# A change to a kernel

A Trainium2 kernel in raw Bass. Each change is traced through the code before it is run; then its result is given, and at the end why.

## The inputs

From the reference program:

~~~python
kernel_name = 'mk_decoder_postln_d1_seqx_r4_542f23'
~~~

The reference program's inputs, by name, type and shape:

~~~text
x: float32 [8, 512, 256]
ctx_1024: float32 [8, 512, 256]
L0_attn_Wqkv: float32 [256, 768]
L0_attn_Wout: float32 [256, 256]
L0_xattn_w_q: float32 [256, 256]
L0_xattn_b_q: float32 [256]
L0_xattn_w_k: float32 [256, 256]
L0_xattn_b_k: float32 [256]
L0_xattn_w_v: float32 [256, 256]
L0_xattn_b_v: float32 [256]
L0_xattn_w_o: float32 [256, 256]
L0_xattn_b_o: float32 [256]
L0_ffn_gate_w: float32 [8, 256]
L0_ffn_we_gate: float32 [8, 256, 256]
L0_ffn_we_up: float32 [8, 256, 256]
L0_ffn_we_down: float32 [8, 256, 256]
L0_ffn_ws_gate: float32 [512, 256]
L0_ffn_ws_up: float32 [512, 256]
L0_ffn_ws_down: float32 [256, 512]
~~~

## The kernel

This version passes the check below. Parts that the changes do not touch are left out, as marked.

~~~python
import concourse.bass as bass
from concourse import mybir
from contextlib import ExitStack
from dataclasses import dataclass, field
import numpy as np
F32 = mybir.dt.float32
F32R = mybir.dt.float32r
ALU = mybir.AluOpType
ACT = mybir.ActivationFunctionType
AX = mybir.AxisListType
P = 128
B, T, D = 8, 512, 256
H, HD = 16, 16
TT = T // P
FC = D // P
HG = 4
NG = H // HG
HM = H // FC
NSC, RING = 3, 4
# ... lines 20 to 25 left out
NMAX = H * TT
# ... lines 27 to 29 left out
HI, LO = 0, 1
# ... lines 31 to 33 left out
FIRST, SECOND = 0, 1
SELF, CROSS = 0, 1
LAG = 2
TASKS = {
# ... lines 38 to 74 left out
C6 = {
    0: [("ck", 0, 7)], 1: [("nm1", 1, 6), ("ot1", 0, 5)], 2: [("ot1", 1, 5), ("cq", 1, 7)],
    3: [("ot1", 2, 5), ("ck", 1, 7)], 4: [("ot1", 3, 5), ("cv", 0, 7)], 5: [("nm1", 2, 6), ("cv", 1, 7)], 7: [("nt1", 0, 5)],
    8: [("nt1", 1, 5)], 9: [("nm1", 3, 6), ("w1", 0, 5)], 10: [("w1", 1, 5)], 11: [("ln1", 0, 5)], 12: [("ln1", 1, 5)],
# ... lines 79 to 88 stand in the diff
       "ot0": TT, "ot1": TT, "nm0": NG, "nm1": NG, "x": 1, "c": 1}
SPLIT = ("q", "k", "ck", "cq", "xt", "nt0", "nt1", "nm0", "nm1", "x", "c")
# ... lines 91 to 95 left out
class Half:
# ... lines 97 to 132 left out
    def owners(self):
# ... lines 134 to 138 left out
    def base(self):
# ... lines 140 to 147 left out
    return kind in PER and kind not in ("x", "c")
def job_at(kind):
    return NM_AT if kind in ("nm0", "nm1") else JOB_AT
# ... lines 151 to 157 left out
        before = (CROSS, b - 3) if exists(b - 3) else (SELF, b - 1)
    else:
        before = (SELF, b + LAG) if exists(b + LAG) else (CROSS, b - 1)
# ... lines 161 to 167 left out
def first(k, before=None):
# ... lines 169 to 172 left out
def second(k, before=None):
# ... lines 174 to 181 left out
    own.table = {**own.table, 11: [("x", 0, 1)], 15: [("q", 0, 1)]}
# ... lines 183 to 192 left out
def behind_loop():
    s7, c4, c5, c6, c7 = (SELF, B - 1), (CROSS, B - 4), (CROSS, B - 3), (CROSS, B - 2), (CROSS, B - 1)
    seventh = first(B - 1, second(B - 2))
    seventh.table = {**seventh.table, **shifted(S7, B - 1)}
# ... lines 197 to 203 left out
    post = Half("post", shifted(TASKS[FIRST], B + 2), last, None, None, c7, c6, c7, result={14: B - 1})
    return [seventh, fifth, sixth, last, post]
def upto(kind, b, n):
    return b * PER[kind] + n + 1
def upto_x1b(b):
    return b * (TT + 1) + TT
def wait_alone(eng, s, value, met, least):
    value = value if isinstance(value, int) else eng.snap(eng.to_reg(value))
# ... lines 212 to 219 stand in the diff
        def sem(name):
            return ctx.enter_context(nc.semaphore(name))
        stage = sb("stage", [P, FC, SLOTS, T], F32R)
        nf = sb("nf", [P, 2, FC, T], F32R)
# ... lines 224 to 227 left out
        xg = sb("xg", [P, 2, FC, T], F32R)
        qk = sb("qk", [P, 2, H // 2, T], F32R)
        on = sb("on", [P, TT, D])
        res = sb("res", [P, TT, D])
# ... lines 232 to 238 stand in the diff
        xin = sb("xin", [P, TT, D])
        rot = res[:, :, :].rearrange("p (a u) d -> p a (u d)", a=2)
# ... lines 241 to 252 left out
        mhalf = sb("mhalf", [P, TT, 1])
        eps = sb("eps", [P, TT, 1])
# ... lines 255 to 262 stand in the diff
        consts_dma = sem("consts_dma")
        in_sem = {n: sem(f"{n}_in") for n in ("x", "c", "xin")}
        job_done = {k: sem(f"{k}_done") for k in PER if k not in ("x", "c")}
        read = {k: sem(f"{k}_read") for k in job_done}
        hi_done = {k: sem(f"{k}_hi") for k in SPLIT}
        lo_done = {k: sem(f"{k}_lo") if k in ("q", "k", "x", "c") else read[k] for k in SPLIT}
        sin_done = {k: sem(f"{k}_sin") for k in ("q", "k")}
        roped = {k: sem(f"{k}_roped") for k in ("q", "k")}
        self_out = [sem(f"self_out{m}") for m in range(FC)]
        cross_out = [sem(f"cross_out{m}") for m in range(FC)]
        stack_in = [[sem(f"stack_in{a}{g}") for g in range(NG)] for a in range(2)]
        smax_done, max_done, st_done, exp_done, pv_done, oev_done = (
# ... lines 275 to 288 left out
        def bank(slot):
            return ps_ring[:, slot, :]
        def is_ahead(b):
            return isinstance(b, int) and b >= B
# ... lines 293 to 308 left out
        def _(sp):
# ... lines 310 to 324 left out
            def stack(inst, before, g):
# ... lines 326 to 328 left out
                if before:
                    free = before[1] * NMAX + 4 * TT * (g + 1)
                    free = free if isinstance(free, int) else sp.snap(sp.to_reg(free))
# ... lines 332 to 346 left out
            shares = slots_x.rearrange("g p t d -> (g p t) d").rearrange("(k p a) d -> k p a d", k=B, p=P)
            def load_ahead(n):
                if n == 0:
                    sp.wait_ge(lo_done["c"], upto("c", B - 1, 0))
# ... lines 351 to 356 stand in the diff
                        sp.wait_ge(x2_out, AHEAD * 16)
                    if n == 2:
                        sp.wait_ge(roped["k"], upto("k", B - 1, 1))
                        sp.wait_ge(roped["q"], upto("q", B - 1, 1))
                    if n == 3:
                        sp.wait_ge(x1b_done, upto_x1b(B - 1))
                        sp.wait_ge(job_done["xt"], upto("xt", B - 1, 1))
                    sp.dma_start(rows_ahead(n - 1), x2_rows[n - 1, :, :, :]).then_inc(in_sem["xin"], 16)
# ... lines 365 to 425 left out
        def _(pool):
            nc.gpsimd.memset(ident[:, :], 0.0).then_inc(consts, 1)
            pool.wait_ge(consts, 1)
            nc.gpsimd.affine_select(out=ident[:, :], in_=ident[:, :], compare_op=ALU.not_equal, fill=1.0,
                                    base=0, pattern=[[-1, P]], channel_multiplier=1).then_inc(consts, 1)
# ... lines 431 to 440 left out
            def split_lo(kind, b, n, out, value, high):
                pool.wait_ge(hi_done[kind], upto(kind, b, n))
                nc.gpsimd.tensor_tensor(out, value, high.bitcast(F32), ALU.subtract).then_inc(lo_done[kind], 1)
            def half(h):
                for s in range(STEPS):
# ... lines 446 to 449 left out
                    for kind, n, b in h.table.get(s, []):
# ... lines 451 to 460 left out
                        if kind in ("qf", "kf"):
                            c = 0 if kind == "qf" else 1
# ... lines 463 to 469 stand in the diff
                            split_lo("c", b, 0, cf[:, LO, :, :], raw[:, :, :], cf[:, HI, :, :])
                        if kind in ("w0", "w1"):
# ... lines 472 to 497 left out
        def _(act):
# ... lines 499 to 515 left out
            def split_hi(kind, b, n, out, value, bias=None):
                if kind in job_done and kind not in ("q", "k"):
                    act.wait_ge(job_done[kind], upto(kind, b, n))
                if bias is None:
                    ins = nc.scalar.activation(out, value, ACT.Copy)
                else:
                    ins = nc.scalar.activation(out, value, ACT.Identity, bias=bias)
                ins.then_inc(hi_done[kind], 1)
# ... lines 524 to 541 left out
            def task(kind, n, b, slot):
# ... lines 543 to 550 left out
                if kind in ("v", "cv"):
                    a = SELF if kind == "v" else CROSS
                    room = values_room((a, b))
                    held = b - 2 if isinstance(b, int) and room != 2 and values_room((a, b - 1)) == 2 else b - 1
                    if exists(held) and room != 2:
                        act.wait_ge(pv_done[a], held * STEPS + STEPS)
                    act.wait_ge(job_done[kind], upto(kind, b, n))
                    nc.scalar.activation(va[:, room, 2 * n:2 * n + 2, :, 0:HD],
                                         bank(slot).rearrange("p (t h d) -> p t h d", t=2, h=H),
                                         ACT.Copy).then_inc(read[kind], 1)
                if kind == "x":
                    act.wait_ge(in_sem["x"], b * 16 + 16)
# ... lines 563 to 572 stand in the diff
                    split_hi("c", b, 0, cf[:, HI, :, :], raw[:, :, :])
                if kind in ("ln0", "ln1"):
# ... lines 575 to 608 left out
            def half(h):
                if h.name == "own0":
                    act.wait_ge(w_ready, 3)
                for s in range(STEPS):
# ... lines 613 to 627 left out
                    for j in range(HG):
# ... lines 629 to 632 left out
                        if h.cur:
                            a, b = h.cur
                            act.wait_ge(st_done[a], b * NMAX + HG * s + j + 1)
# ... lines 636 to 640 left out
                            nc.scalar.activation(prob[:, s % 2, j, :], ps_sc[:, score_bank(h.cur, HG * s + j), :],
                                                 ACT.Exp, scale=HD ** -0.5).then_inc(exp_done[a], 1)
                    if s == 0 and h.tail:
                        head_outputs(h.tail, h.older, NG - 1)
# ... lines 645 to 650 stand in the diff
            def weights_lo(of, at):
                dve.wait_ge(w_hi, at)
                nc.vector.tensor_tensor(w[:, LO, :, of], staged_self[:, :, of], w[:, HI, :, of].bitcast(F32),
                                        ALU.subtract).then_inc(w_ready, 1)
            weights_lo(QK, 2)
            def split_lo(kind, b, n, out, high, value, bias=None):
                dve.wait_ge(hi_done[kind], upto(kind, b, n))
                if bias is None:
                    ins = nc.vector.tensor_tensor(out, value, high.bitcast(F32), ALU.subtract)
                else:
                    ins = nc.vector.scalar_tensor_tensor(out=out, in0=value, scalar=bias, in1=high.bitcast(F32),
                                                         op0=ALU.add, op1=ALU.subtract)
                ins.then_inc(read[kind], 1)
# ... lines 664 to 779 left out
        def _(pe):
# ... lines 781 to 783 left out
            def products(out, pairs):
                parts = [(a, b) for a, b in ((HI, HI), (HI, LO), (LO, HI))]
                for n, (l, r) in enumerate(pairs):
                    for k, (a, b) in enumerate(parts):
                        ins = nc.tensor.matmul(out, l(a), r(b), start=(n == 0 and k == 0),
                                               stop=(n == len(pairs) - 1 and k == len(parts) - 1))
                return ins
            def free(user):
                if user and user[0] == "max":
                    (a, b), n = user[1:]
                    pe.wait_ge(max_done[a], b * NMAX + n + 1)
                elif user:
                    kind, n, b = user
                    pe.wait_ge(read[kind], upto(kind, b, n))
# ... lines 798 to 869 left out
            def head_outputs(inst, before, s):
# ... lines 871 to 875 left out
                if c == 0:
                    if g:
                        pe.wait_ge(oev_done[a], b * NG + g)
                    elif before:
                        pe.wait_ge(oev_done[before[0]], before[1] * NG + NG)
                for j in range(HG):
                    ins = nc.tensor.matmul(ps_out[32 * j:32 * j + 32, :], va[:, values_room(inst), c, HG * g + j, :],
# ... lines 883 to 888 stand in the diff
                if h.name == "own2":
                    pe.wait_ge(consts, 11)
                owners, slots = (h.before.owners() if h.before else [None] * RING), h.slots
# ... lines 892 to 896 left out
                for s in range(STEPS):
                    turn = h.maxima(s)
                    for j in range(HG):
# ... lines 900 to 907 left out
                            inst, n = turn[j]
                            scores_max(inst, n, take(("max", inst, n), ("max", inst[0], n)))
# ... lines 910 to 915 stand in the diff
EXPERTS = list(range(NE, NE + NSHARED)) + list(range(NE))
NX = len(EXPERTS)
I = 256
IC = I // P
CAP = -(-5 * B * T * 2 // (4 * NE))
PLACES = NE * CAP
CH = 256
CT = CH // P
NCH = CAP // CH
# ... lines 925 to 930 left out
SELECTED = 16
CHOSEN = 19
TOKENS = B * T
ROW_W, ROW_N = D, D + NE
# ... lines 935 to 941 stand in the diff
MARGIN = 4
# ... lines 943 to 946 left out
ROOMS = {"we": [3, 2, 3, FC, I], "x2f": [B, 2, FC, T], "weraw": [2, 3, FC, I]}
# ... lines 948 to 977 stand in the diff
        ym = sb("ym", [P, MARGIN, TT, D])
# ... lines 979 to 988 left out
        sel = sb("sel", [P, TT + 1, NE], BF16)
        carry = sb("carry", [P, 1, NE])
        xs = sb("xs", [P, NCH, CT, ROW])
        cw = sb("cw", [P, KEPT, CT, 1])
# ... lines 993 to 1018 stand in the diff
        xs_in = [sem(f"xs_in{c}") for c in range(NCH)]
        picked = sem("picked")
        added = [sem(f"added{c}") for c in range(NCH)]
        even_in = [sem(f"even_in{s}") for s in range(3)]
        both_done, total_done, moments_done, rstd_done, norm_done = (
            sem("both_done"), sem("total_done"), sem("moments_done"), sem("rstd2d"), sem("norm_done"))
        out_done = sem("out_done")
        TURNS, NJ = (B - AHEAD) * FC, len(JOBS)
# ... lines 1027 to 1031 left out
        def by_pairs(eng, count, body, unit=1):
# ... lines 1033 to 1052 left out
        def out_of_job(j, pair):
            return 2 * j + pair + 1 + (CT * CHUNKS if j >= LATE else 0)
# ... lines 1055 to 1061 stand in the diff
                return None
            n = e + 1 + NSHARED
            par = (j // NCH + 1) % 2
            return n, par, (kk + 1 if par else kk + 2) + 1
        even_rows = sums[0:TOKENS, :].rearrange("(i t p) d -> i p t d", t=TT, p=P)
        odd_rows = x2[0:TOKENS, :].rearrange("(i t p) d -> i p t d", t=TT, p=P)
        @block.sync
        def _(sp):
            def load_block(i):
# ... lines 1071 to 1084 stand in the diff
                    sp.wait_ge(scattered[i % HELD], PER_BLOCK * (i // HELD + 1))
                    if i + HELD == B - 1:
                        sp.wait_ge(x2_out, B * 16)
                    load_block(i + HELD)
                sp.wait_ge(ym_done, out_of_job(i, 1))
                sp.dma_start(even_rows[i], ym[:, i % MARGIN, :, :]).then_inc(sums_out[i % MARGIN], 16)
                if i < 3:
                    sp.wait_ge(w_lo, i + 2)
                    load_weights(i + 3, EXPERTS[i + 3])
            def load_chunk(g, c):
                sp.dma_start(xs[:, c, :, :], slots_x[g]).then_inc(xs_in[c], 16)
            for i in range(B - HELD, B):
                sp.wait_ge(scattered[i % HELD], PER_BLOCK * (i // HELD + 1))
            for g in range(NCH - 1):
                load_chunk(g, g)
            def chunk(kk, j):
# ... lines 1101 to 1112 stand in the diff
                sp.dma_start(total(n), even_rows[JOBS[B + n][0]]).then_inc(even_in[n // 3], 16)
            def load_odd(n):
                sp.dma_start(xin[:, n % HELD, :, 0:D], odd_rows[JOBS[B + n][0]]).then_inc(x_in[n % HELD], 16)
            for c in range(NCH):
                sp.wait_ge(added[c], 16 * CT * (NE - 1))
            sp.wait_ge(dn_done, of_chunk(CHUNKS - NCH - 1))
            for n in range(6):
                load_even(n)
            for c in range(NCH):
                sp.wait_ge(added[c], 16 * CT * NE)
# ... lines 1123 to 1134 left out
                sp.wait_ge(norm_done, TT * (n + 1))
                sp.dma_start(out[JOBS[B + n][0], :, :, :], total(n)).then_inc(out_done, 16)
# ... lines 1137 to 1155 stand in the diff
                if i < AHEAD:
                    pool.wait_ge(x_in[q], 16)
                pool.wait_ge(step_done, (i + 1) * ROUTE_STEPS)
# ... lines 1159 to 1162 left out
                            None, bounds_check=PLACES - 1, oob_is_err=False).then_inc(scattered[q], 16)
            def add(kk, j):
# ... lines 1165 to 1173 stand in the diff
                        ys[:, c, t, :], None, bounds_check=TOKENS + CAP - 1, oob_is_err=True, compute_op=ALU.add) \
                        .then_inc(added[c], 16)
# ... lines 1176 to 1178 left out
            def both(n):
                pool.wait_ge(even_in[n // 3], 16 * (2 if n // 3 == 2 else 3))
                pool.wait_ge(x_in[n % HELD], in_of_odd(n))
                nc.gpsimd.tensor_tensor(total(n), total(n), xin[:, n % HELD, :, 0:D], ALU.add).then_inc(both_done, 1)
            for n in range(2):
                both(n)
            for n in range(B):
# ... lines 1186 to 1196 left out
                pool.wait_ge(rstd_done, 4 * n + 3)
                nc.gpsimd.tensor_tensor(shift[:, q, :, :], shift[:, q, :, :], rstd[:, q, :, :], ALU.mult) \
# ... lines 1199 to 1206 stand in the diff
                                     wraw[:, par, :, :, :].rearrange("p a f i -> p (a f i)"),
                                     ACT.Copy).then_inc(w_hi, 1)
            def x_hi(i, f):
                act.wait_ge(xt_done, (i - AHEAD) * FC + f + 1)
                nc.scalar.activation(xf[:, i, HI, f, :], ps_t[:, 0, :], ACT.Copy).then_inc(xhi_done, 1)
            def table(function, i):
                nc.scalar.activation(warm[:, int(function == ACT.Exp), i:i + 1], eps[:, 0, :], function)
            def scores(i):
                act.wait_ge(shift_done, i + 1)
                nc.scalar.activation(r32[:, 1, :, :], r32[:, 0, :, :], ACT.Exp).then_inc(exp_done, 1)
# ... lines 1217 to 1223 left out
            def h_hi(j, c):
                act.wait_ge(h_done, of_job(j, c))
                if c == 0:
                    if j in (LATE, LATE + 1):
                        act.wait_ge(dn_done, of_chunk(CHUNKS - 2 + j - LATE))
                    elif j >= 2:
                        act.wait_ge(dn_done, of_job(j - 2, 1))
                nc.scalar.activation(hf[:, j % 2, HI, c, :], h[:, c, :], ACT.Copy).then_inc(hhi_done, 1)
            def keep(j):
                for pair in range(2):
# ... lines 1234 to 1236 left out
                    nc.scalar.activation(ym[:, j % MARGIN, 2 * pair:2 * pair + 2, :].rearrange("p t d -> p (t d)"),
                                         ps_dn[:, pair, :], ACT.Copy).then_inc(ym_done, 1)
            def keep_logits(i):
                act.wait_ge(products_done, i + 1)
# ... lines 1241 to 1249 stand in the diff
                if AHEAD <= i + 1 < B:
                    x_hi(i + 1, 0)
# ... lines 1252 to 1261 stand in the diff
                    scores(i + 1)
                    table(ACT.Silu, i + 1)
# ... lines 1264 to 1327 left out
            for n in range(6, B):
                norm(n)
# ... lines 1330 to 1341 stand in the diff
                                        ALU.subtract).then_inc(w_lo, 1)
            def x_lo(i, f):
                dve.wait_ge(xhi_done, (i - AHEAD) * FC + f + 1)
# ... lines 1345 to 1351 stand in the diff
            one, two = (choice[:, c, :, :] for c in range(2))
            number, first_place = (idx[:, c, :, :] for c in range(2))
            def wide(a):
                return a.to_broadcast([P, TT, NE])
            def make_step(i, done):
                def step(ins):
                    done[0] += 1
                    ins.then_inc(step_done, 1)
                    dve.wait_ge(step_done, i * ROUTE_STEPS + done[0])
                return step
            def choose(i):
                done = [0]
                step = make_step(i, done)
# ... lines 1365 to 1378 left out
                step(v.tensor_tensor(eq, rest, wide(top2), ALU.is_equal))
                step(v.tensor_tensor(cand, eq, number, ALU.mult))
                step(v.tensor_reduce(j2, cand, axis=AX.X, op=ALU.min))
# ... lines 1382 to 1387 stand in the diff
                assert done[0] == CHOSEN, done
            def take_counts(i):
                step = make_step(i, [CHOSEN])
                dve.wait_ge(cnt_done, i + 1)
                step(v.tensor_tensor(pos, counts[:, 0:TT, :], carry[:, :, :].to_broadcast([P, TT, NE]), ALU.add))
                v.tensor_tensor(carry[:, :, :], carry[:, :, :], counts[:, TT:TT + 1, :], ALU.add).then_inc(ready, 1)
            def place(i):
                q, done = i % HELD, [CHOSEN + 1]
                step = make_step(i, done)
# ... lines 1397 to 1412 left out
            def product(j, c):
                dve.wait_ge(silu_done, of_job(j, c))
                dve.wait_ge(gu_done, gu_of_job(j, 2 * c + 1))
                if j == LATE:
                    dve.wait_ge(hlo_done, of_chunk(CHUNKS - 2 + c))
                elif j:
                    dve.wait_ge(hlo_done, of_job(j - 1, c))
                nc.vector.tensor_tensor(h[:, c, :], ps_gu[:, 2 * c + 1, :], sg[:, c, :], ALU.mult).then_inc(h_done, 1)
            def h_lo(j, c):
                dve.wait_ge(hhi_done, of_job(j, c))
                nc.vector.tensor_tensor(hf[:, j % 2, LO, c, :], h[:, c, :], hf[:, j % 2, HI, c, :].bitcast(F32),
                                        ALU.subtract).then_inc(hlo_done, 1)
            choose(0)
# ... lines 1426 to 1439 stand in the diff
                    choose(i + 1)
            for j in range(B, LATE):
# ... lines 1442 to 1444 left out
            def pick(g, c, e):
                after(dve, added[c], 16 * CT * e)
                dve.wait_ge(xs_in[c], 16 * (e + 1))
                if is_chunk(g - 1):
                    dve.wait_ge(picked, PICKS * g)
# ... lines 1450 to 1501 left out
            for j in range(LATE, NJ):
                for c in range(IC):
                    product(j, c)
                    h_lo(j, c)
                    if (j, c) in MOMENTS_AT:
                        moments(MOMENTS_AT[j, c])
# ... lines 1508 to 1514 stand in the diff
                    for k, (a, b) in enumerate(parts):
                        ins = nc.tensor.matmul(o, l(a), r(b), start=(n == 0 and k == 0),
                                               stop=(n == len(pairs) - 1 and k == len(parts) - 1))
                return ins
            def turn(i, f):
                if f == 0:
                    pe.wait_ge(x_in[i % HELD], 16 * (i // HELD + 1))
# ... lines 1522 to 1526 left out
            def count(i):
                pe.wait_ge(step_done, i * ROUTE_STEPS + SELECTED)
                nc.tensor.matmul(counts[:, :, :], before[:, :], sel[:, :, :], start=True, stop=False)
                for d in range(1, TT + 1):
                    ins = nc.tensor.matmul(counts[:, d:, :], ones[:, :], sel[:, 0:TT + 1 - d, :], start=False,
                                           stop=(d == TT))
                ins.then_inc(cnt_done, 1)
            def gate_or_up(j, c, kind):
                i, n = JOBS[j]
                read = h_done if kind else silu_done
                if j == LATE:
                    pe.wait_ge(read, of_chunk(CHUNKS - 2 + c))
                elif j:
                    pe.wait_ge(read, of_job(j - 1, c))
                products(ps_gu[:, 2 * c + kind, :],
                         [(lambda a, f=f: weights[n][:, a, kind, f, P * c:P * c + P], lambda b, f=f: xf[:, i, b, f, :])
                          for f in range(FC)]).then_inc(gu_done, 1)
            def gate_up(j, c):
                for kind in range(2):
                    gate_or_up(j, c, kind)
            def down_pair(j, pair):
                i, n = JOBS[j]
                if pair == 0:
                    pe.wait_ge(hlo_done, of_job(j, IC - 1))
                if j == LATE:
                    pe.wait_ge(ym_done, out_of_chunk(CHUNKS - 2 + pair, CT - 1))
                elif j > B + MARGIN:
                    pe.wait_ge(total_done, 2 * (j - 1 - B) + pair + 1)
                elif j:
                    pe.wait_ge(ym_done, out_of_job(j - 1, pair))
                for half in range(2):
                    t = P * (2 * pair + half)
                    ins = products(ps_dn[:, pair, D * half:D * half + D],
                                   [(lambda a, c=c: hf[:, j % 2, a, c, t:t + P], lambda b, c=c: weights[n][:, b, 2, c, :])
                                    for c in range(IC)])
                ins.then_inc(dn_done, 1)
            def down(j):
                for pair in range(2):
                    down_pair(j, pair)
            def score(i):
                after(pe, xlo_done, (i - AHEAD) * FC + FC)
                products(ps_t[0:NE, 0, :], [(lambda a, f=f: wg[:, a, f, :], lambda b, f=f: xf[:, i, b, f, :])
                                            for f in range(FC)]).then_inc(products_done, 1)
            def turn_logits(i):
                pe.wait_ge(kept_done, i + 1)
                after(pe, ready, i + 2)
# ... lines 1573 to 1600 stand in the diff
                    pe.wait_ge(xlo_done, TURNS + g - 1)
                else:
                    pe.wait_ge(xlo_done, TURNS)
                    pe.wait_ge(ready, B + 2)
# ... lines 1605 to 1608 left out
                ins.then_inc(xt_done, 1)
# ... lines 1610 to 1647 left out
            for j in range(LATE + 1, NJ):
                for c in range(IC):
                    gate_up(j, c)
                down(j - 1)
# ... lines 1652 to 1667 stand in the diff
        return np.ascontiguousarray(a.reshape(a.shape[0], TT, P, D).transpose(0, 2, 1, 3))
    def by_feature(a):
        return np.ascontiguousarray(a.transpose(0, 2, 1).reshape(a.shape[0], FC, P, T).transpose(0, 2, 1, 3))
# ... lines 1671 to 1681 left out
    down = np.concatenate([f["L0_ffn_we_down"].transpose(0, 2, 1), shared(f["L0_ffn_ws_down"].T)])
    w_moe = np.ascontiguousarray(np.stack([gate, up, down], axis=1).reshape(NX, 3, FC, P, I).transpose(0, 3, 1, 2, 4))
# ... lines 1684 to 1696 left out
def kernel(**inputs):
# ... lines 1698 to 1703 left out
    scratch = {n: nc.dram_tensor(n, s, F32, kind="Internal").ap() for n, s in SCRATCH.items()}
# ... lines 1705 to 1708 left out
~~~

## The check

Each version is built for the chip and then run in the instruction-level simulator with its race detector on. The run must end, and the outputs must be finite and agree with the reference within bounds. A version can fail by a data race, a semaphore race, a deadlock, NaN or inf, wrong values, a read of memory that it has not written, or a refusal by the build. The simulator fills memory that was never written with NaN and refuses most reads of bytes that still belong to an earlier tile.

## Change 1, to the kernel above

~~~diff
--- before.py
+++ after.py
@@ -79,10 +79,11 @@
     13: [("nm1", 0, 7)], 14: [("x1b", 0, 7)],
 }
 AHEAD = 3
+GATE = B + 3
 C7 = {
-    0: [("c", 0, B)], 1: [("nm1", 1, 7), ("ot1", 0, 6)], 2: [("ot1", 1, 6)], 3: [("ot1", 2, 6)], 4: [("ot1", 3, 6)],
-    5: [("nm1", 2, 7), ("c", 0, B + 1)], 6: [("xt", 0, B), ("c", 0, B + 2)], 7: [("nt1", 0, 6)], 8: [("nt1", 1, 6)],
-    9: [("nm1", 3, 7), ("w1", 0, 6)], 10: [("w1", 1, 6)], 11: [("xt", 1, B), ("ln1", 0, 6)], 12: [("xt", 0, B + 1), ("ln1", 1, 6)],
+    0: [("c", 0, B)], 1: [("nm1", 1, 7), ("ot1", 0, 6)], 2: [("ot1", 1, 6)], 3: [("ot1", 2, 6)], 4: [("ot1", 3, 6), ("c", 0, B + 1)],
+    5: [("nm1", 2, 7)], 6: [("nt1", 0, 6)], 7: [("nt1", 1, 6)], 8: [("w1", 0, 6), ("c", 0, B + 2)],
+    9: [("nm1", 3, 7), ("w1", 1, 6), ("c", 0, B + 3)], 10: [("xt", 0, B), ("ln1", 0, 6)], 11: [("xt", 1, B), ("ln1", 1, 6)], 12: [("xt", 0, B + 1)],
     13: [("xt", 1, B + 1)], 14: [("xt", 0, B + 2), ("x1b", 0, 8)], 15: [("xt", 1, B + 2)],
 }
 PER = {"q": 2, "k": 2, "v": 2, "ck": 2, "cv": 2, "xt": 2, "cq": 2, "nt0": 2, "nt1": 2, "w0": 2, "w1": 2,
@@ -212,8 +213,11 @@
     eng.wait_ge(met, least)
     eng.wait_ge(s, value)
 def attention_phase(nc, x, xT, cT, w_att, tables, b_cols, bo_rows, x2, hbm_self, hbm_cross, slots_x, sums,
-                    w_first, x2_out, rooms):
+                    w_first, w_gate, index, numbers, x2_out, rooms, banks, held, made):
     expert_rooms, block_rooms, raw_rooms = rooms
+    ident, wg, wgraw, idx, tok, spare, by_expert = held
+    gu_done, products_done, kept_done, logits_done = made
+    ps_gu, _, ps_t = banks
     with ExitStack() as ctx:
         def sb(name, shape, dt=F32):
             return ctx.enter_context(nc.sbuf_tensor(name, shape, dt))
@@ -232,7 +236,6 @@
         raw = sb("raw", [P, FC, T])
         cosq = sb("cosq", [P, 2, T])
         w = sb("w", [P, 2, FC, NW], F32R)
-        ident = sb("ident", [P, P])
         trig = sb("trig", [P, 2, T])
         bcol = sb("bcol", [P, 3, FC])
         bo = sb("bo", [P, D])
@@ -255,8 +258,8 @@
         zeros = sb("zeros", [P, ROW])
         one = sb("one", [P, 1])
         ps_sc = ctx.enter_context(nc.psum_tensor("ps_sc", [P, NSC, T], F32))
+        ps_out = ctx.enter_context(nc.psum_tensor("ps_out", [P, T], F32))
         ps_ring = ctx.enter_context(nc.psum_tensor("ps_ring", [P, RING, T], F32))
-        ps_out = ctx.enter_context(nc.psum_tensor("ps_out", [P, T], F32))
         x2_rows = x2[0:B * T, :].rearrange("(i t p) d -> i p t d", t=TT, p=P)
         raw_w = [sem("raw_w0"), sem("raw_w1")]
         w_hi, w_ready, consts = sem("w_hi"), sem("w_ready"), sem("consts")
@@ -351,6 +354,10 @@
                     sp.wait_ge(lo_done["k"], upto("k", B - 1, 1))
                     sp.wait_ge(lo_done["q"], upto("q", B - 1, 1))
                     sp.dma_start(raw_rooms[:, 0, :, :, :], w_first).then_inc(in_sem["c"], 16)
+                    sp.dma_start(wgraw[:, :, :], w_gate).then_inc(in_sem["c"], 16)
+                    sp.dma_start(idx[:, :, :, :], index).then_inc(in_sem["c"], 16)
+                    sp.dma_start(tok[:, :, :], numbers[:, 0:TT, :]).then_inc(in_sem["c"], 16)
+                    sp.dma_start(spare[:, :, :, :].rearrange("p c t o -> p (c t) o"), numbers[:, TT:, :]).then_inc(in_sem["c"], 16)
                 else:
                     if n == 1:
                         sp.wait_ge(read["w0"], upto("w0", B - 1, 1))
@@ -463,7 +470,9 @@
                             split_lo(kind[0], b, n, stage[:, n, 2 * c + LO, :], cosq[:, c, :], stage[:, n, 2 * c, :])
                         if kind == "x":
                             split_lo("x", b, 0, xf[:, LO, :, :], raw[:, :, :], xf[:, HI, :, :])
-                        if kind == "c" and is_ahead(b):
+                        if kind == "c" and is_ahead(b) and b == GATE:
+                            split_lo("c", b, 0, wg[:, LO, :, :], wgraw[:, :, :], wg[:, HI, :, :])
+                        elif kind == "c" and is_ahead(b):
                             split_lo("c", b, 0, expert_rooms[:, 0, LO, b - B, :, :], raw_rooms[:, 0, b - B, :, :],
                                      expert_rooms[:, 0, HI, b - B, :, :])
                         elif kind == "c":
@@ -563,10 +572,13 @@
                     wait_done(act, job_done["v"], "v", b - 1, 1)
                     split_hi("x", b, 0, xf[:, HI, :, :], raw[:, :, :])
                 if kind == "c" and is_ahead(b):
-                    act.wait_ge(in_sem["c"], B * 16 + 16)
+                    act.wait_ge(in_sem["c"], B * 16 + 16 * 5)
                     for m in range(FC):
                         act.wait_ge(cross_out[m], B * 16)
-                    split_hi("c", b, 0, expert_rooms[:, 0, HI, b - B, :, :], raw_rooms[:, 0, b - B, :, :])
+                    if b == GATE:
+                        split_hi("c", b, 0, wg[:, HI, :, :], wgraw[:, :, :])
+                    else:
+                        split_hi("c", b, 0, expert_rooms[:, 0, HI, b - B, :, :], raw_rooms[:, 0, b - B, :, :])
                 elif kind == "c":
                     act.wait_ge(in_sem["c"], b * 16 + 16)
                     wait_done(act, job_done["cv"], "cv", b - 1, 1)
@@ -645,6 +657,8 @@
                     if h.cur and s % TT == 0 and s:
                         head_outputs(h.cur, h.prv, s // TT - 1)
             every_period(act, half)
+            act.wait_ge(products_done, 1)
+            nc.scalar.activation(by_expert[:, :], ps_t[0:NE, 0, :], ACT.Copy).then_inc(kept_done, 1)
         @block.vector
         def _(dve):
             nc.vector.memset(qk[32:SIDE, 1, :, :].bitcast(F32), 1.0).then_inc(w_ready, 1)
@@ -883,6 +897,23 @@
                                            prob[:, s % 2, j, :], start=(c == 0), stop=(c == TT - 1),
                                            tile_position=(0, 32 * j))
                 ins.then_inc(pv_done[a], 1)
+            def first_block(c, kind):
+                if (c, kind) == (0, 0):
+                    pe.wait_ge(lo_done["c"], upto("c", GATE, 0))
+                    pe.wait_ge(lo_done["xt"], upto("xt", B, 1))
+                    pe.wait_ge(exp_done[CROSS], B * NMAX)
+                    pe.wait_ge(oev_done[CROSS], B * NG)
+                products(ps_gu[:, 2 * c + kind, :], [(lambda a, f=f: expert_rooms[:, 0, a, kind, f, P * c:P * c + P],
+                                lambda p, f=f: block_rooms[:, 0, p, f, :]) for f in range(FC)]).then_inc(gu_done, 1)
+            def first_logits(owners):
+                free(owners[2])
+                products(ps_t[0:NE, 0, :], [(lambda a, f=f: wg[:, a, f, :], lambda p, f=f: block_rooms[:, 0, p, f, :])
+                                            for f in range(FC)]).then_inc(products_done, 1)
+                free(owners[3])
+                pe.wait_ge(kept_done, 1)
+                for t in range(TT):
+                    ins = nc.tensor.transpose(ps_t[:, 1, NE * t:NE * t + NE], by_expert[:, P * t:P * t + P], ident[0:NE, 0:NE])
+                ins.then_inc(logits_done, 1)
             def half(h):
                 if h.name == "own0":
                     pe.wait_ge(consts, 10)
@@ -910,6 +941,14 @@
                         for kind, n, b in h.table.get(s, []):
                             if is_job(kind) and j == job_at(kind):
                                 job(kind, n, b, take((kind, n, b), (kind, n)))
+                    if h.name == "post" and s == 4:
+                        first_block(0, 0)
+                    if h.name == "post" and s == 8:
+                        first_block(0, 1)
+                    if h.name == "post" and s == 10:
+                        first_block(1, 0)
+                        first_block(1, 1)
+                        first_logits(owners)
             every_period(pe, half)
 NE = 8
 NSHARED = 2
@@ -935,7 +974,7 @@
 ROW = D + 2 * NE
 PICKS = 3
 KEPT = NCH
-HELD = 3
+HELD = 4
 EARLY = 2
 JOBS = [(i, 0) for i in range(B)] + [(i, 1) for i in range(B - EARLY, B)] + [(i, 1) for i in range(B - EARLY)]
 LATE = B + EARLY
@@ -948,30 +987,26 @@
 def rooms_ahead(nc):
     with ExitStack() as ctx:
         return [ctx.enter_context(nc.sbuf_tensor(name, [P] + ROOMS[name], F32 if name == "weraw" else F32R)) for name in ROOMS]
-def moe_phase(nc, x2, slots_x, sums, w_moe, w_gate, index, numbers, out, x2_out, rooms):
+def moe_phase(nc, x2, slots_x, sums, w_moe, out, x2_out, rooms, banks, held, made):
     with ExitStack() as ctx:
         def sb(name, shape, dt=F32):
             return ctx.enter_context(nc.sbuf_tensor(name, shape, dt))
         expert_rooms, xf, wraw = rooms
+        ident, wg, wgraw, idx, tok, spare, by_expert = held
+        gu_done, products_done, kept_done, logits_done = made
         sums_room = sb("totals", [P, 9, TT, D])
         for name in ("x2f", "weraw"):
             sb("held_" + name, [P] + ROOMS[name])
         def sem(name):
             return ctx.enter_context(nc.semaphore(name))
         w1 = sb("we1", [P, 2, 3, FC, I], F32R)
-        wg = sb("wg", [P, 2, FC, NE], F32R)
-        wgraw = sb("wgraw", [P, FC, NE])
-        ident = sb("ident2", [P, P])
         before = sb("before", [P, P], BF16)
         ones = sb("ones", [P, P], BF16)
-        idx = sb("idx", [P, 2, TT, NE])
         mhalf = sb("mhalf2", [P, TT, 1])
         mone = sb("mone", [P, TT, 1])
         eps = sb("eps2", [P, TT, 1])
         warm = sb("warm", [P, 2, B])
         xin = sb("x2in", [P, HELD, TT, ROW])
-        tok = sb("tok", [P, TT, 1])
-        spare = sb("spare", [P, NCH, CT, 1])
         sg = sb("sg", [P, 2, T])
         h = sb("h", [P, 2, T])
         hf = sb("hf", [P, 2, 2, IC, T], F32R)
@@ -993,26 +1028,21 @@
         extra = sb("extra", [P, CT, 1])
         dest = sb("dest", [P, KEPT, CT], U32)
         ys = sb("ys", [P, NCH, CT, D])
-        by_expert = sb("by_expert", [NE, T])
         w0, w2, w3 = (expert_rooms[:, k, :, :, :, :] for k in range(3))
         weights = (w0, w1[:, :, :, :, :], w2, w3)
         def total(n):
             return sums_room[:, n, :, :]
-        ps_gu = ctx.enter_context(nc.psum_tensor("ps_gu", [P, 4, T], F32))
-        ps_dn = ctx.enter_context(nc.psum_tensor("ps_dn", [P, 2, T], F32))
-        ps_t = ctx.enter_context(nc.psum_tensor("ps_t", [P, 2, T], F32))
+        ps_gu, ps_dn, ps_t = banks
         logits = ps_t[:, 1, 0:TT * NE].rearrange("p (t e) -> p t e", t=TT)
         counts = ps_t[:, 1, P:P + (TT + 1) * NE].rearrange("p (t e) -> p t e", e=NE)
         w_in = [sem("w_in0"), sem("w_in1")]
-        idx_in = sem("idx_in")
         w_hi, w_lo, consts, ready = sem("we_hi"), sem("we_lo"), sem("consts2"), sem("ready")
         x_in = [sem(f"x2_in{q}") for q in range(HELD)]
         xt_done, xhi_done, xlo_done = sem("xt2_done"), sem("xhi_done"), sem("xlo_done")
-        products_done, kept_done = sem("products_done"), sem("kept_done")
-        logits_done, shift_done, exp_done, step_done, cnt_done = (
-            sem("logits_done"), sem("shift_done"), sem("rexp_done"), sem("step_done"), sem("cnt_done"))
-        gu_done, silu_done, h_done, hhi_done, hlo_done = (
-            sem("gu_done"), sem("silu_done"), sem("h_done"), sem("hhi_done"), sem("hlo_done"))
+        shift_done, exp_done, step_done, cnt_done = (
+            sem("shift_done"), sem("rexp_done"), sem("step_done"), sem("cnt_done"))
+        silu_done, h_done, hhi_done, hlo_done = (
+            sem("silu_done"), sem("h_done"), sem("hhi_done"), sem("hlo_done"))
         dn_done, ym_done = sem("dn_done"), sem("ym_done")
         sums_out = [sem(f"sums_out{q}") for q in range(MARGIN)]
         scattered = [sem(f"scattered{q}") for q in range(HELD)]
@@ -1055,7 +1085,7 @@
         def out_of_chunk(g, t):
             return 2 * LATE + CT * g + t + 1
         def in_of_odd(n):
-            return 16 * (len(range(n % HELD, B, HELD)) + n // HELD + 1)
+            return 16 * (B // HELD + n // HELD + 1)
         def split_next(kk, j):
             e, c = 2 * kk + j // NCH, j % NCH
             if c != 2 or (isinstance(e, int) and not 1 <= e < NE - 1):
@@ -1071,14 +1101,11 @@
                 sp.dma_start(xin[:, i % HELD, :, 0:D], odd_rows[i]).then_inc(x_in[i % HELD], 16)
             def load_weights(n, expert):
                 sp.dma_start(wraw[:, n % 2, :, :, :], w_moe[expert]).then_inc(w_in[n % 2], 16)
-            sp.dma_start(wgraw[:, :, :], w_gate).then_inc(idx_in, 16)
-            sp.dma_start(idx[:, :, :, :], index).then_inc(idx_in, 16)
-            sp.dma_start(tok[:, :, :], numbers[:, 0:TT, :]).then_inc(idx_in, 16)
-            sp.dma_start(spare[:, :, :, :].rearrange("p c t o -> p (c t) o"), numbers[:, TT:, :]).then_inc(idx_in, 16)
             load_block(0)
             load_weights(1, EXPERTS[1])
             load_block(1)
             load_block(2)
+            load_block(3)
             load_weights(2, EXPERTS[2])
             for i in range(B):
                 if i + HELD < B:
@@ -1101,12 +1128,12 @@
                 g = chunk_of(kk, j)
                 if is_chunk(g + NCH - 1):
                     if is_chunk(g - 1):
-                        wait_alone(sp, picked, PICKS * g, idx_in, 64)
-                        wait_alone(sp, xt_done, TURNS + g, idx_in, 64)
+                        wait_alone(sp, picked, PICKS * g, x_in[0], 16)
+                        wait_alone(sp, xt_done, TURNS + g, x_in[0], 16)
                     load_chunk(g + NCH - 1, (j - 1) % NCH)
                 e = 2 * kk + j // NCH
                 if j % NCH == 3 and (not isinstance(e, int) or 1 <= e < NE - 3):
-                    wait_alone(sp, w_lo, e + 2 + NSHARED, idx_in, 64)
+                    wait_alone(sp, w_lo, e + 2 + NSHARED, x_in[0], 16)
                     load_weights((j // NCH + 3) % 2, e + 3)
             by_pairs(sp, CHUNKS, chunk, NCH)
             def load_even(n):
@@ -1137,19 +1164,16 @@
             sp.wait_ge(out_done, 16 * B)
         @block.gpsimd
         def _(pool):
-            nc.gpsimd.memset(ident[:, :], 0.0).then_inc(consts, 1)
             nc.gpsimd.memset(before[:, :], 1.0).then_inc(consts, 1)
             nc.gpsimd.memset(ones[:, :], 1.0).then_inc(consts, 1)
             nc.gpsimd.memset(mhalf[:, :, :], -0.5).then_inc(consts, 1)
             nc.gpsimd.memset(eps[:, :, :], EPS).then_inc(consts, 1)
             nc.gpsimd.memset(xin[:, :, :, D:ROW], 0.0).then_inc(consts, 1)
             nc.gpsimd.memset(mone[:, :, :], -1.0).then_inc(consts, 1)
-            pool.wait_ge(consts, 7)
-            nc.gpsimd.affine_select(out=ident[:, :], in_=ident[:, :], compare_op=ALU.not_equal, fill=1.0,
-                                    base=0, pattern=[[-1, P]], channel_multiplier=1).then_inc(consts, 1)
+            pool.wait_ge(consts, 6)
             nc.gpsimd.affine_select(out=before[:, :], in_=before[:, :], compare_op=ALU.is_gt, fill=0.0,
                                     base=0, pattern=[[1, P]], channel_multiplier=-1).then_inc(consts, 1)
-            pool.wait_ge(consts, 9)
+            pool.wait_ge(consts, 7)
             rows_x = slots_x.rearrange("g p t d -> (g p t) d")
             for i in range(B):
                 q = i % HELD
@@ -1165,9 +1189,9 @@
                 g, c, e = chunk_of(kk, j), j % NCH, 2 * kk + j // NCH
                 if c == 0 and is_chunk(g - 2 * NCH):
                     for n in range(NCH):
-                        wait_alone(pool, added[n], 16 * CT * (e - 1), consts, 9)
-                wait_alone(pool, picked, PICKS * (g + 1), consts, 9)
-                wait_alone(pool, ym_done, out_of_chunk(g, CT - 1), consts, 9)
+                        wait_alone(pool, added[n], 16 * CT * (e - 1), consts, 7)
+                wait_alone(pool, picked, PICKS * (g + 1), consts, 7)
+                wait_alone(pool, ym_done, out_of_chunk(g, CT - 1), consts, 7)
                 for t in range(CT):
                     nc.gpsimd.indirect_dma_start(
                         x2 if j // NCH else sums, bass.IndirectOffsetOnAxis(ap=dest[:, c, t:t + 1], axis=0),
@@ -1199,8 +1223,6 @@
                     .then_inc(rstd_done, 1)
         @block.scalar
         def _(act):
-            act.wait_ge(idx_in, 64)
-            nc.scalar.activation(wg[:, HI, :, :], wgraw[:, :, :], ACT.Copy).then_inc(w_hi, 2)
             def split_hi(at, par, loaded):
                 act.wait_ge(w_in[par], 16 * (loaded - 1 + par))
                 nc.scalar.activation(weights[at][:, HI, :, :, :].rearrange("p a f i -> p (a f i)"),
@@ -1241,9 +1263,7 @@
                 if i:
                     act.wait_ge(logits_done, i)
                 nc.scalar.activation(by_expert[:, :], ps_t[0:NE, 0, :], ACT.Copy).then_inc(kept_done, 1)
-            act.wait_ge(consts, 9)
-            keep_logits(0)
-            table(ACT.Exp, 0)
+            act.wait_ge(consts, 7)
             scores(0)
             table(ACT.Silu, 0)
             for i in range(B):
@@ -1252,10 +1272,13 @@
                 gate(i, 0)
                 if AHEAD <= i + 1 < B:
                     x_hi(i + 1, 1)
-                h_hi(i, 0)
+                if i:
+                    h_hi(i, 0)
                 gate(i, 1)
                 if i + 1 < B:
                     keep_logits(i + 1)
+                if i == 0:
+                    h_hi(0, 0)
                 h_hi(i, 1)
                 if i + 1 < B:
                     table(ACT.Exp, i + 1)
@@ -1330,12 +1353,9 @@
         @block.vector
         def _(dve):
             nc.vector.memset(sel[:, TT, :], 0.0).then_inc(w_lo, 1)
-            nc.vector.memset(carry[:, :, :], 0.0).then_inc(ready, 1)
-            dve.wait_ge(w_hi, 2)
-            nc.vector.tensor_tensor(wg[:, LO, :, :], wgraw[:, :, :], wg[:, HI, :, :].bitcast(F32), ALU.subtract) \
-                .then_inc(ready, 1)
+            nc.vector.memset(carry[:, :, :], 0.0).then_inc(ready, 2)
             def split_lo(at, par, n):
-                dve.wait_ge(w_hi, n + 2)
+                dve.wait_ge(w_hi, n)
                 nc.vector.tensor_tensor(weights[at][:, LO, :, :, :].rearrange("p a f i -> p (a f i)"),
                                         wraw[:, par, :, :, :].rearrange("p a f i -> p (a f i)"),
                                         weights[at][:, HI, :, :, :].rearrange("p a f i -> p (a f i)").bitcast(F32),
@@ -1345,7 +1365,6 @@
                 nc.vector.tensor_tensor(xf[:, i, LO, f, :], ps_t[:, 0, :], xf[:, i, HI, f, :].bitcast(F32),
                                         ALU.subtract).then_inc(xlo_done, 1)
             dve.wait_ge(ready, 2)
-            dve.wait_ge(idx_in, 64)
             v = nc.vector
             mx, total_e, inv, top1, j1, top2, j2, den = (r4[:, k, :, :] for k in range(8))
             shifted, e, s, eq, cand, rest, pos, past, weight = (r32[:, k, :, :] for k in range(9))
@@ -1382,6 +1401,9 @@
                 step(v.tensor_tensor(two, number, wide(j2), ALU.is_equal))
                 step(v.tensor_tensor(sel[:, 0:TT, :], one, two, ALU.add))
                 assert done[0] == SELECTED, done
+            def weigh_choice(i):
+                done = [SELECTED]
+                step = make_step(i, done)
                 step(v.scalar_tensor_tensor(out=den, in0=top1, scalar=1e-20, in1=top2, op0=ALU.add, op1=ALU.add))
                 step(v.reciprocal(inv, den))
                 step(v.tensor_tensor(weight, s, wide(inv), ALU.mult))
@@ -1426,14 +1448,20 @@
             for i in range(B):
                 if AHEAD <= i + 1 < B:
                     x_lo(i + 1, 0)
+                weigh_choice(i)
                 product(i, 0)
+                if i == 0:
+                    product(0, 1)
                 if AHEAD <= i + 1 < B:
                     x_lo(i + 1, 1)
                 h_lo(i, 0)
+                if i == 0:
+                    h_lo(0, 1)
                 take_counts(i)
                 place(i)
-                product(i, 1)
-                h_lo(i, 1)
+                if i:
+                    product(i, 1)
+                    h_lo(i, 1)
                 if 1 <= i < 4:
                     split_lo(i, i % 2, i)
                 if i + 1 < B:
@@ -1508,7 +1536,6 @@
             moments(B - 1)
         @block.tensor
         def _(pe):
-            pe.wait_ge(consts, 9)
             def products(o, pairs):
                 parts = ((HI, HI), (HI, LO), (LO, HI))
                 for n, (l, r) in enumerate(pairs):
@@ -1573,28 +1600,33 @@
                 for t in range(TT):
                     ins = nc.tensor.transpose(logits[:, t, :], by_expert[:, P * t:P * t + P], ident[0:NE, 0:NE])
                 ins.then_inc(logits_done, 1)
-            pe.wait_ge(ready, 2)
-            score(0)
-            for i in range(B):
-                if AHEAD <= i + 1 < B:
+            score(1)
+            gate_or_up(1, 0, 0)
+            pe.wait_ge(consts, 7)
+            count(0)
+            gate_or_up(1, 0, 1)
+            gate_or_up(1, 1, 0)
+            turn_logits(1)
+            gate_or_up(1, 1, 1)
+            score(2)
+            down(0)
+            count(1)
+            turn_logits(2)
+            for i in range(2, B):
+                if i + 1 < B:
                     turn(i + 1, 0)
-                gate_or_up(i, 0, 0)
-                if i == 0:
-                    turn_logits(0)
-                gate_or_up(i, 0, 1)
-                if AHEAD <= i + 1 < B:
+                gate_up(i, 0)
+                if i + 1 < B:
                     turn(i + 1, 1)
                 gate_or_up(i, 1, 0)
                 count(i)
                 gate_or_up(i, 1, 1)
                 if i + 1 < B:
                     score(i + 1)
-                if i:
-                    down_pair(i - 1, 0)
+                down_pair(i - 1, 0)
                 if i + 1 < B:
                     turn_logits(i + 1)
-                if i:
-                    down_pair(i - 1, 1)
+                down_pair(i - 1, 1)
             def chunk_turn(g, p, c, e):
                 pe.wait_ge(xs_in[c], 16 * (e + 1))
                 if is_chunk(g - 2):
@@ -1652,16 +1684,23 @@
             down(NJ - 1)
 SCRATCH = {"x2": [TOKENS + CAP, D], "hbm_self": [FC, P, SLOTS, T], "hbm_cross": [FC, P, SLOTS, T],
            "slots_x": [CHUNKS, P, CT, ROW], "sums": [TOKENS + CAP, D]}
+BANKS = {"ps_gu": 4, "ps_dn": 2, "ps_t": 2}
+def banks_ahead(nc):
+    with ExitStack() as ctx:
+        return [ctx.enter_context(nc.psum_tensor(name, [P, n, T], F32)) for name, n in BANKS.items()]
+HELD_ROOMS = {"ident": [P, P], "wg": [P, 2, FC, NE], "wgraw": [P, FC, NE], "idx": [P, 2, TT, NE], "tok": [P, TT, 1],
+              "spare": [P, NCH, CT, 1], "by_expert": [NE, T]}
 def program(nc, ap, scratch, out):
     with ExitStack() as ctx:
-        x2_out, rooms = ctx.enter_context(nc.semaphore("x2_out")), rooms_ahead(nc)
-        phases(nc, ap, scratch, out, x2_out, rooms)
-def phases(nc, ap, scratch, out, x2_out, rooms):
+        x2_out = ctx.enter_context(nc.semaphore("x2_out"))
+        made = [ctx.enter_context(nc.semaphore(n)) for n in ("gu_done", "products_done", "kept_done", "logits_done")]
+        held = [ctx.enter_context(nc.sbuf_tensor(n, shape, F32R if n == "wg" else F32)) for n, shape in HELD_ROOMS.items()]
+        phases(nc, ap, scratch, out, x2_out, rooms_ahead(nc), banks_ahead(nc), held, made)
+def phases(nc, ap, scratch, out, x2_out, rooms, banks, held, made):
     attention_phase(nc, ap["x"], ap["xT"], ap["cT"], ap["w_att"], ap["tables"], ap["b_cols"], ap["bo_rows"],
                     scratch["x2"], scratch["hbm_self"], scratch["hbm_cross"], scratch["slots_x"],
-                    scratch["sums"], ap["w_moe"][EXPERTS[0]], x2_out, rooms)
-    moe_phase(nc, scratch["x2"], scratch["slots_x"], scratch["sums"], ap["w_moe"], ap["w_gate"], ap["index"],
-              ap["numbers"], out, x2_out, rooms)
+                    scratch["sums"], ap["w_moe"][EXPERTS[0]], ap["w_gate"], ap["index"], ap["numbers"], x2_out, rooms, banks, held, made)
+    moe_phase(nc, scratch["x2"], scratch["slots_x"], scratch["sums"], ap["w_moe"], out, x2_out, rooms, banks, held, made)
 def layout(inp):
     f = {k: np.asarray(v) for k, v in inp.items()}
     def by_token(a):
~~~

### Trace

1. The hunks, in order.
- C7: "c" moves to steps 0, 4, 8, 9 with a fourth task GATE = 11; nt1, w1, ln1 move one step earlier; xt B moves to steps 10 and 11.
- Attention gets held rooms, four semaphores and the MoE banks; `ident` leaves its own list; `ps_out` is allocated before `ps_ring`.
- SP: four extra loads on `in_sem["c"]`. Pool and ACT: gate-weight split. ACT tail: `by_expert` copy. PE: `first_block`, `first_logits` in "post".
- HELD 3 to 4, with `in_of_odd`.
- MoE loses wg, ident, idx, tok and spare setup; consts 9 becomes 7; `w_hi` offset 2 goes; ready starts at 2.
- ACT, DVE and PE orders change for block 0; `weigh_choice` is split off `choose`.
- `program` allocates held, rooms and banks.

2. Names and arguments. `held` unpacks ident, wg, wgraw, idx, tok, spare, by_expert, which is the key order of HELD_ROOMS. `made` unpacks gu, products, kept, logits, the order in `program`. Both call lists match the new signatures. wg is F32R as before.

3. Bank overlay. `banks_ahead` leaves its ExitStack, so the addresses are free again: ps_gu 0-3, ps_dn 4-5, ps_t 6-7. Attention then places ps_sc 0-2, ps_out 3, ps_ring 4-7. So ps_gu covers scores and ps_out; ps_t covers ring slots 2 and 3.

4. Does `first_block` write banks 0-3 while they are read? It waits `exp_done[CROSS]` for 8·NMAX (every cross score read by Exp) and `oev_done[CROSS]` for 8·NG = 32, the last eviction of ps_out. Self instances precede the last cross instance. PE issues its own matmuls in order. Closed by those two waits.

5. Are the operands written? `lo_done["c"]` ≥ upto("c", 11, 0) = 12: eight real blocks and four ahead tasks, in table order at steps 0, 4, 8, 9, give exactly 12. Each lo waits its hi, so expert room 0 and wg are complete. `lo_done["xt"]` is `read["xt"]`; upto("xt", 8, 1) = 18 covers both feature halves of block 0, made at steps 10 and 11 of the half before "post". No cycle there.

6. The five loads on one semaphore. ACT waits `B * 16 + 16 * 5`, the full sum, so no partial count can satisfy it. The Trainium skill's DMA page says only the full count means the data landed. Earlier waits b·16+16 cannot be fed by the new loads, because `load_ahead(0)` first waits `lo_done["c"]` for block 7. idx, tok and spare ride on the same wait.

7. Do the earlier "c" tasks overwrite attention data still live? The destination is the same expert room, and each ahead task, at any step, waits all of `cross_out[m] ≥ B*16`. wg is a held room of its own. The data waits do not depend on the step number.

8. `first_logits` at post step 10: `free(owners[2])` then matmul into bank 6; `free(owners[3])`, then `pe.wait_ge(kept_done, 1)`. ACT raises kept_done only after `every_period`, that is after post step 15. Can ACT need a PE job issued after step 10? PER is wholly printed and holds no ln1 or x1b, so those are not PE jobs. C6 places the last job w1 at steps 9 and 10, and the call comes after the j loop of step 10. `TASKS[FIRST]` itself is left out; if `post` kept a ring job of it past 10 this could hang, and nothing printed shows one. The printed analogue ends at 10.

9. Bank 6: ACT reads ps_t[0:NE, 0] after products_done 1; PE's next write there is `score(1)`, after the same PE waited kept_done 1. Bank 7: four fp32 transposes at columns NE·t match `logits` in the MoE phase. The ident and by_expert operands are SBUF, the output PSUM: legal. The PSUM collision rule (bank × quadrant, Trainium skill, PSUM page) is met by the waits.

10. MoE counts. consts: six memsets, wait 6, one affine_select, wait 7: total 7. `ready`: memset gives 2, `take_counts(i)` makes i+3; `turn_logits(1)` waits 3. w_hi no longer gets the 2, and split_lo waits n: n = 1 is the first split. w_lo still starts with the sel memset. All consistent.

11. Does DVE lose an ordering by starting `choose(0)` on logits_done 1? idx reaches it through GATE → PE. The later part of choose needs exp_done from ACT, which waited consts 7. xin column writes in `place` follow cnt_done, issued after PE's consts 7. No gap in the printed lines.

12. Walk block 0. PE: score(1), gate(1,0,0) on silu(0,0), count(0) on step 16, gate(1,0,1) on h_done(0,0), gate(1,1,0) on silu(0,1), turn_logits(1). ACT: gate(0,0), gate(0,1), keep_logits(1) on products_done 2, h_hi(0,0), h_hi(0,1). DVE: weigh_choice(0), product(0,0), product(0,1), h_lo twice, take_counts(0). h_lo needs h_hi, which needs keep_logits(1), which needs score(1) and logits_done 1, raised in attention. take_counts needs count(0), which precedes turn_logits(1). No cycle.

13. Block 1. PE: gate(1,1,1), score(2), down(0), count(1), turn_logits(2). hlo(0,1) was done in block 0. count(1) needs choose(1) (logits_done 2, scores(1) after h_hi(0,1)). DVE take_counts(1) precedes product(1,1) and needs just count(1). ACT h_hi(1,0) needs product(1,0), earlier on DVE. turn_logits(2): kept 3, ready 4. It closes.

14. Middle i = 2: turn(3, 0) writes bank 6 after kept 3 was waited in turn_logits(2). x_in[3] ≥ 16 is `load_block(3)`. down_pair(1, 0) needs ym of job 0. h_hi(2,0) needs dn of job 0, issued before. Last i = 7: no turn or score; down_pair(6, ·). Job 7's down remains for the left-out tail, as formerly.

15. Steps: SELECTED 16 plus den, inv, weight = 19 = CHOSEN, so both asserts hold. top1, top2 and s are used before choose(i+1) rewrites them.

16. HELD = 4: each x_in slot takes 8//4 = 2 blocks, then odd n: 16·(2 + n//4 + 1), right for n = 0 to 7. Block 7 is loaded at i = 3 after x2_out 128. Pool's direct wait covers i < 3; for i = 3 on, the turn's x_in wait precedes place. `wait_alone` on x_in[0] ≥ 16 is long met. The load_odd loop is partly left out.

17. Space: xin grows by 4·272·4 = 4352 bytes, held adds about 2.5 KB to attention. The totals cannot be formed from the printed lines.

18. Weighing: no fault found. The riskiest access is the transposes and by_expert copy in banks 6 and 7 across the phase border, closed by `free(owners[2])`, `free(owners[3])` and `kept_done`. The remaining doubts are hidden post jobs after step 10 (a hang) and space. The forecast is a pass.

Verdict before the run: it passes the check (chance of passing: 77 in 100).

### Result

The version passed the check. It also gave the right result on a Trainium2 chip.

## Why change 1 passed

A near version read memory that it had not written, or went out of bounds:

~~~text
RuntimeError: Attempt to read data for psum tensor ps_t (id: 6) accessed memory that's potentially conflicting with
  - ps_ring (line 261, 
~~~

From that version to this one:

~~~diff
--- before.py
+++ after.py
@@ -214,8 +214,9 @@
     eng.wait_ge(s, value)
 def attention_phase(nc, x, xT, cT, w_att, tables, b_cols, bo_rows, x2, hbm_self, hbm_cross, slots_x, sums,
-                    w_first, w_gate, index, numbers, x2_out, rooms, held, made):
+                    w_first, w_gate, index, numbers, x2_out, rooms, banks, held, made):
     expert_rooms, block_rooms, raw_rooms = rooms
     ident, wg, wgraw, idx, tok, spare, by_expert = held
     gu_done, products_done, kept_done, logits_done = made
+    ps_gu, _, ps_t = banks
     with ExitStack() as ctx:
         def sb(name, shape, dt=F32):
@@ -658,5 +659,5 @@
             every_period(act, half)
             act.wait_ge(products_done, 1)
-            nc.scalar.activation(by_expert[:, :], bank(2)[0:NE, :], ACT.Copy).then_inc(kept_done, 1)
+            nc.scalar.activation(by_expert[:, :], ps_t[0:NE, 0, :], ACT.Copy).then_inc(kept_done, 1)
         @block.vector
         def _(dve):
@@ -903,15 +904,14 @@
                     pe.wait_ge(exp_done[CROSS], B * NMAX)
                     pe.wait_ge(oev_done[CROSS], B * NG)
-                out = (ps_sc[:, 0, :], ps_sc[:, 1, :], ps_sc[:, 2, :], ps_out[:, :])[2 * c + kind]
-                products(out, [(lambda a, f=f: expert_rooms[:, 0, a, kind, f, P * c:P * c + P],
+                products(ps_gu[:, 2 * c + kind, :], [(lambda a, f=f: expert_rooms[:, 0, a, kind, f, P * c:P * c + P],
                                 lambda p, f=f: block_rooms[:, 0, p, f, :]) for f in range(FC)]).then_inc(gu_done, 1)
             def first_logits(owners):
                 free(owners[2])
-                products(bank(2)[0:NE, :], [(lambda a, f=f: wg[:, a, f, :], lambda p, f=f: block_rooms[:, 0, p, f, :])
+                products(ps_t[0:NE, 0, :], [(lambda a, f=f: wg[:, a, f, :], lambda p, f=f: block_rooms[:, 0, p, f, :])
                                             for f in range(FC)]).then_inc(products_done, 1)
                 free(owners[3])
                 pe.wait_ge(kept_done, 1)
                 for t in range(TT):
-                    ins = nc.tensor.transpose(bank(3)[:, NE * t:NE * t + NE], by_expert[:, P * t:P * t + P], ident[0:NE, 0:NE])
+                    ins = nc.tensor.transpose(ps_t[:, 1, NE * t:NE * t + NE], by_expert[:, P * t:P * t + P], ident[0:NE, 0:NE])
                 ins.then_inc(logits_done, 1)
             def half(h):
@@ -988,5 +988,5 @@
     with ExitStack() as ctx:
         return [ctx.enter_context(nc.sbuf_tensor(name, [P] + ROOMS[name], F32 if name == "weraw" else F32R)) for name in ROOMS]
-def moe_phase(nc, x2, slots_x, sums, w_moe, out, x2_out, rooms, held, made):
+def moe_phase(nc, x2, slots_x, sums, w_moe, out, x2_out, rooms, banks, held, made):
     with ExitStack() as ctx:
         def sb(name, shape, dt=F32):
@@ -1033,7 +1033,5 @@
         def total(n):
             return sums_room[:, n, :, :]
-        ps_gu = ctx.enter_context(nc.psum_tensor("ps_gu", [P, 4, T], F32))
-        ps_dn = ctx.enter_context(nc.psum_tensor("ps_dn", [P, 2, T], F32))
-        ps_t = ctx.enter_context(nc.psum_tensor("ps_t", [P, 2, T], F32))
+        ps_gu, ps_dn, ps_t = banks
         logits = ps_t[:, 1, 0:TT * NE].rearrange("p (t e) -> p t e", t=TT)
         counts = ps_t[:, 1, P:P + (TT + 1) * NE].rearrange("p (t e) -> p t e", e=NE)
@@ -1687,4 +1685,8 @@
 SCRATCH = {"x2": [TOKENS + CAP, D], "hbm_self": [FC, P, SLOTS, T], "hbm_cross": [FC, P, SLOTS, T],
            "slots_x": [CHUNKS, P, CT, ROW], "sums": [TOKENS + CAP, D]}
+BANKS = {"ps_gu": 4, "ps_dn": 2, "ps_t": 2}
+def banks_ahead(nc):
+    with ExitStack() as ctx:
+        return [ctx.enter_context(nc.psum_tensor(name, [P, n, T], F32)) for name, n in BANKS.items()]
 HELD_ROOMS = {"ident": [P, P], "wg": [P, 2, FC, NE], "wgraw": [P, FC, NE], "idx": [P, 2, TT, NE], "tok": [P, TT, 1],
               "spare": [P, NCH, CT, 1], "by_expert": [NE, T]}
@@ -1694,10 +1696,10 @@
         made = [ctx.enter_context(nc.semaphore(n)) for n in ("gu_done", "products_done", "kept_done", "logits_done")]
         held = [ctx.enter_context(nc.sbuf_tensor(n, shape, F32R if n == "wg" else F32)) for n, shape in HELD_ROOMS.items()]
-        phases(nc, ap, scratch, out, x2_out, rooms_ahead(nc), held, made)
-def phases(nc, ap, scratch, out, x2_out, rooms, held, made):
+        phases(nc, ap, scratch, out, x2_out, rooms_ahead(nc), banks_ahead(nc), held, made)
+def phases(nc, ap, scratch, out, x2_out, rooms, banks, held, made):
     attention_phase(nc, ap["x"], ap["xT"], ap["cT"], ap["w_att"], ap["tables"], ap["b_cols"], ap["bo_rows"],
                     scratch["x2"], scratch["hbm_self"], scratch["hbm_cross"], scratch["slots_x"],
-                    scratch["sums"], ap["w_moe"][EXPERTS[0]], ap["w_gate"], ap["index"], ap["numbers"], x2_out, rooms, held, made)
-    moe_phase(nc, scratch["x2"], scratch["slots_x"], scratch["sums"], ap["w_moe"], out, x2_out, rooms, held, made)
+                    scratch["sums"], ap["w_moe"][EXPERTS[0]], ap["w_gate"], ap["index"], ap["numbers"], x2_out, rooms, banks, held, made)
+    moe_phase(nc, scratch["x2"], scratch["slots_x"], scratch["sums"], ap["w_moe"], out, x2_out, rooms, banks, held, made)
 def layout(inp):
     f = {k: np.asarray(v) for k, v in inp.items()}
~~~

The change lets the attention phase's PE compute block 0's first expert products and gate logits in banks that `ps_sc`, `ps_out` and `ps_ring` also name. The easiest place to break is the logits hand-over at the end: PE writes them in attention, and the MoE phase reads them as `logits = ps_t[:, 1, 0:TT * NE]`.

In the near version PE wrote `bank(2)[0:NE, :]` and `bank(3)[:, NE * t:NE * t + NE]`, that is, through `ps_ring`, and only `moe_phase` made its own `ps_t`. Its message names a read of `ps_t` that conflicts with `ps_ring`: the bytes belonged to another tensor. The message does not say which read; the first logits read in the MoE phase is likely.

Here `banks_ahead` makes `ps_t` and `ps_gu` once, the list goes to both phases, and writer and reader use the same name: `ps_t[:, 1, NE * t:NE * t + NE]`. The deciding rule, that bytes must be read under the tensor that wrote them, comes from the message and the stated check.

Reuse in time is kept by `free(owners[2])`, `free(owners[3])`, `pe.wait_ge(kept_done, 1)` and, for banks 0 to 3, the waits on `exp_done[CROSS]` and `oev_done[CROSS]`.

The trace in hindsight. Steps 3, 4, 8 and 9 decided it: the overlay puts `ps_gu` on banks 0 to 3 and `ps_t` on 6 and 7, and each first write is behind a wait for the old reader. Step 9 noted that the transposes land where `logits` reads but never stated that the tensor name must be the same, which is what the near version broke. Recounted: 12 for GATE, 18 for `xt`, consts 7, 19 steps, 4352 bytes for `xin`. Step 8 is false in one point: `C6` also prints `13: [("nm1", 0, 7)]`, and `nm1` is a job kind in `PER`, so `w1` is not its last job and the printed analogue ends at step 13, not 10. No printed line falsifies another step. Step 8 rested on `TASKS[FIRST]`, left out, for no ring job after step 10; step 16 on part of the odd loads; step 17 left space open. The pass settles the hang and the space doubts for this build.

To carry over. When work moves across a phase border into PSUM that two allocations overlay, check that the writer and the later reader use one and the same tensor, and that a wait on the old tensor's last reader stands before the first write.
